# A change to a kernel

A Trainium2 kernel in raw Bass. Each change is traced through the code before it is run; then its result is given, and at the end why.

## The inputs

The reference program's inputs, by name, type and shape:

~~~text
x: float32 [2, 512, 1024]
ctx_4096: float32 [2, 1024, 1024]
g_xattn: float32 [2]
g_ffn: float32 [2]
L0_xattn_x1_scale: float32 [1]
L0_xattn_x1_zp: float32 [1]
L0_xattn_x2_scale: float32 [1]
L0_xattn_x2_zp: float32 [1]
L0_ffn_W_org: float32 [1024, 1024]
L0_ffn_lora_down: float32 [8, 1024, 64]
L0_ffn_lora_up: float32 [8, 64, 1024]
L0_ffn_lora_keys: float32 [8, 128]
L0_ffn_Wq: float32 [128, 1024]
L1_xattn_Wq: float32 [1024, 1024]
L1_xattn_Wk: float32 [1024, 256]
L1_xattn_Wv: float32 [1024, 256]
L1_xattn_Wo: float32 [1024, 1024]
L1_ffn_gate_w: float32 [1025, 3]
L1_ffn_gate_b: float32 [3]
L1_ffn_w1: float32 [3, 1024, 1024]
L1_ffn_b1: float32 [3, 1024]
L1_ffn_w2: float32 [3, 1024, 1024]
L1_ffn_b2: float32 [3, 1024]
~~~

## The kernel

This version passes the check below. Parts that the changes do not touch are left out, as marked.

~~~python
from contextlib import ExitStack
import numpy as np
import concourse.bass as bass
from concourse import mybir
F32 = mybir.dt.float32
BF16 = mybir.dt.bfloat16
I32 = mybir.dt.int32
ALU = mybir.AluOpType
ACT = mybir.ActivationFunctionType
AX = mybir.AxisListType
P = 128
B, S, D = 2, 512, 1024
SC = 1024
KT = D // P
TT = B * S // P
TB = S // P
# ... lines 17 to 20 left out
HEADS, KV_HEADS, HD = 32, 8, 32
REP = HEADS // KV_HEADS
KVD = KV_HEADS * HD
GROUPS = B * KV_HEADS
STEPS = REP * SC // P
EXPERTS, TOPK = 3, 2
SLOTS = B * TOPK
VISION = int(S * 0.3)
# ... lines 29 to 32 left out
WT_LAYOUT = [("kv", 4), ("down", 4), ("org", 8), ("up", 4), ("q", 8), ("o", 8)]
N_WT = sum(n for _, n in WT_LAYOUT)
WT_AT = {name: sum(n for _, n in WT_LAYOUT[:i]) for i, (name, _) in enumerate(WT_LAYOUT)}
# ... lines 36 to 38 left out
RING_E = 4
CHUNKS = [("T", 0, k) for k in range(KT)] + [("T", 1, 0), ("T", 1, 1)]
for _k in range(KT):
    CHUNKS += [("N", *divmod(2 * _k + j, KT)) for j in range(2)] + ([("T", 1, _k + 2)] if _k + 2 < KT else [])
RING = 6
CH0 = 2
# ... lines 45 to 64 stand in the diff
    return v[:, :].rearrange("p (k n) -> p k n", k=KT)
def xt_tile(xt, t, i):
    return per_tile(xt)[:, 4 * i:4 * i + 4, ds(t, P)]
def build(nc, x, ctx_nat, ctx_t, wts, lora_q, lora_keys, scalars, gate_w, w1, b1, w2, b2, out):
    with ExitStack() as ctx:
        def sb(name, shape, dt):
            return ctx.enter_context(nc.sbuf_tensor(name, shape, dt))
        def sem(name):
            return ctx.enter_context(nc.semaphore(name))
        X = sb("X", [P, TT * D], F32)
        XTh = sb("XTh", [P, KT * TT * P], BF16)
        XTl = sb("XTl", [P, KT * TT * P], BF16)
        R = [sb(f"R{i}", [P, KT * D], BF16) for i in range(6)]
        V = sb("V", [P, B * KT * KVD], F32)
        stage_w = [sb(f"stage_w{i}", [P, D], F32) for i in range(2)]
        stage_c = [sb(f"stage_c{i}", [P, D], F32) for i in range(2)]
        xn = [sb(f"xn{i}", [P, D], F32) for i in range(2)]
        identf = sb("identf", [P, P], F32)
        identb = sb("identb", [P, P], BF16)
        onesf = sb("onesf", [P, P], F32)
        onesb = sb("onesb", [P, P], BF16)
        zero = sb("zero", [P, 1], F32)
# ... lines 87 to 94 left out
        carrier = sb("carrier", [P, 1], F32)
        rterm = sb("rterm", [P, TT], F32)
        rowq = sb("rowq", [P, TT], F32)
        mean = sb("mean", [P, B, KT], F32)
        lq = sb("lq", [P, B], F32)
        keys = sb("keys", [P, E_LORA], F32)
# ... lines 101 to 109 stand in the diff
        b1t = sb("b1t", [P, EXPERTS * KT], F32)
        rowabs = sb("rowabs", [P, TT], F32)
        AM = sb("AM", [P, B, 2, TB], F32)
        AS = sb("AS", [P, B, 2], F32)
        rt = sb("rt", [P, B, 4], F32)
        rb = sb("rb", [P, B, EXPERTS], F32)
# ... lines 116 to 123 left out
        kv_h, kv_l = R[0][:, 0:half_r], R[0][:, half_r:]
        down_h, down_l = R[0][:, 0:half_r], R[0][:, half_r:]
        ct_h, ct_l = R[2], R[3]
        Q2 = [R[4], R[5]]
        XQ = XTl
        ring = [st[:, :] for st in stage_c] + [XTh[:, :].bitcast(F32)[:, i * D:(i + 1) * D] for i in range(RING - 2)]
        kb = [[R[1][:, b * half_r + i * 2 * SC:b * half_r + (i + 1) * 2 * SC] for i in range(2)] for b in range(B)]
        junk_q = R[1][:, half_r:half_r + D]
        CB = R[1][:, 0:half_r].bitcast(F32).rearrange("p (b n) -> p b n", b=B)
        org_h, org_l = R[2], R[3]
        up_h, up_l = R[1][:, 0:half_r], R[1][:, half_r:]
        HT_h, HT_l = R[4][:, 0:half_r], R[4][:, half_r:]
        LQW = R[5][:, 0:2 * KT * P].bitcast(F32)
# ... lines 137 to 147 stand in the diff
        rec, onat = xn[1][:, 0:S], xn[1][:, S:]
        w1_h, w1_l, w2_h, w2_l = R[0], R[1], R[2], R[3]
        hid = R[5][:, :].bitcast(F32)
        b2b = xn[0]
        eo = [xn[1][:, 0:HALF], xn[1][:, HALF:]]
        junk = V[:, 0:D // 2].bitcast(BF16)
        stage_e = stage_w + stage_c
        bank = [ctx.enter_context(nc.psum_tensor(f"bank{i}", [P, HALF], F32)) for i in range(8)]
        bank_b = [b[:, :].bitcast(BF16) for b in bank]
        k_scr = nc.dram_tensor("k_scr", [B, 2, KVD, SC], BF16, kind="Internal").ap()
        q_scr = nc.dram_tensor("q_scr", [KT, B, 2, P, S], BF16, kind="Internal").ap()
# ... lines 159 to 187 left out
        k_out = sem("k_out")
# ... lines 189 to 192 left out
        nat_mm = sem("nat_mm")
# ... lines 194 to 207 left out
        q_mm = sem("q_mm")
        q_hi = sem("q_hi")
        q_lo = sem("q_lo")
        q_out = [sem(f"q_out{i}") for i in range(4)]
        minus_row = sem("minus_row")
        qk_in = [sem(f"qk_in{i}") for i in range(3)]
        vs_done = sem("vs_done")
# ... lines 215 to 223 stand in the diff
        p_add = sem("p_add")
        one_mm = sem("one_mm")
        o_out = sem("o_out")
        sum_out = sem("sum_out")
        rec_done = sem("rec_done")
# ... lines 229 to 256 left out
        def _(sp):
            sp.dma_start(sc[:, :], scalars.to_broadcast([P, N_SC])).then_inc(const_in, 16)
            sp.dma_start(keys[:, :], lora_keys).then_inc(const_in, 16)
            sp.dma_start(gwf[:, :], gate_w).then_inc(const_in, 16)
            sp.dma_start(b1t[:, :], b1).then_inc(const_in, 16)
            def load_weights(first, count):
                for n in range(first, first + count):
                    if n >= 2:
                        sp.wait_ge(wt_done, n - 1)
                    sp.dma_start(stage_w[n % 2][:, :], wts[n]).then_inc(w_in[n % 2], 16)
            def load_context(count):
                for _ in range(count):
                    n = loaded[0]
                    loaded[0] += 1
                    if n >= RING:
                        sp.wait_ge(c_done, n - RING + 1)
                    kind, b, k = CHUNKS[n]
                    sp.dma_start(ring[n % RING], (ctx_t if kind == "T" else ctx_nat)[b, k]).then_inc(c_in[n % RING], 16)
            def load_x(t):
                sp.dma_start(X[:, t * D:(t + 1) * D], x[t]).then_inc(x_in[t], 16)
            loaded = [0]
            load_weights(WT_AT["kv"], 1)
            load_context(2)
            load_weights(WT_AT["kv"] + 1, 1)
# ... lines 281 to 283 left out
            load_weights(WT_AT["kv"] + 2, 1)
            load_context(1)
            load_x(2)
            load_weights(WT_AT["kv"] + 3, 1)
# ... lines 288 to 290 left out
            def keys_out(b):
                sp.wait_ge(k_lo, 4 * (b + 1))
                for part, src in enumerate(kb[b]):
                    sp.dma_start(k_scr[b, part].rearrange("(c p) s -> p c s", c=2),
                                 src.rearrange("p (c s) -> p c s", c=2)).then_inc(k_out, 16)
            load_context(RING)
            keys_out(0)
            load_context(len(CHUNKS) - loaded[0])
            load_weights(WT_AT["down"], 4)
            load_weights(WT_AT["org"], 2)
            keys_out(1)
            load_weights(WT_AT["org"] + 2, 4)
            sp.wait_ge(nat_mm, TT)
            sp.dma_start(LQW, lora_q).then_inc(lqw_in, 16)
            load_weights(WT_AT["org"] + 6, 2)
            load_weights(WT_AT["up"], 4)
            load_weights(WT_AT["q"], 8)
            def queries_out(b, c):
                sp.wait_ge(q_lo, KT * b + c + 1)
# ... lines 310 to 339 stand in the diff
                sp.reg_load(reg, idx[0:1, s:s + 1])
                return sp.snap(reg, min_val=0, max_val=EXPERTS - 1)
            def load_expert(n, w, e, first, last):
                for c in range(first, last):
                    if n + c - N_WT >= RING_E:
                        sp.wait_ge(wt_done, n + c - RING_E + 1)
                    sp.dma_start(stage_e[(n + c - N_WT) % RING_E][:, :],
                                 w[bass.ds(e, 1), c].rearrange("o p n -> (o p) n")).then_inc(expert_in(n + c)[0], 16)
            sp.wait_ge(wt_done, N_WT)
            sp.wait_ge(o_step, O_STEPS * GROUPS)
            sp.wait_ge(st_mm, STEPS * GROUPS)
            e = expert(0)
            load_expert(W1_N(0), w1, e, 0, KT)
            for s in range(SLOTS):
                load_expert(W1_N(s) + KT, w2, e, 0, RING_E)
                if s == 0:
                    sp.wait_ge(turned, 3 * TT - 1)
                else:
                    sp.wait_ge(eo_done, 2 * TB * s)
                sp.dma_start(b2b[:, :], b2[bass.ds(e, 1), :].to_broadcast([P, D])).then_inc(b2_in, 16)
# ... lines 360 to 363 left out
            sp.wait_ge(x_out, 16 * TT)
        @block.gpsimd
        def _(pool):
            pool.memset(zero[:, :], 0.0).then_inc(made, 1)
            pool.memset(identf[:, :], 0.0).then_inc(made, 1)
            pool.memset(onesf[:, :], 1.0).then_inc(made, 1)
            pool.wait_ge(made, 3)
            pool.affine_select(out=identf[:, :], in_=identf[:, :], compare_op=ALU.not_equal, fill=1.0, base=0,
                               pattern=[[-1, P]], channel_multiplier=1).then_inc(made, 1)
            def split(n, stage, hi, lo):
                pool.wait_ge(w_in[stage], 16 * ((n - stage) // 2 + 1) if isinstance(n, int) else 8 * n - 8 * stage + 16)
                pool.tensor_tensor(hi, stage_w[stage][:, :], zero[:, :].to_broadcast([P, D]), ALU.add).then_inc(wt_hi, 1)
                pool.wait_ge(wt_hi, n + 1)
                pool.tensor_tensor(lo, stage_w[stage][:, :], hi, ALU.subtract).then_inc(wt_done, 1)
            def split_group(name, hi, lo):
                first, count = WT_AT[name], dict(WT_LAYOUT)[name]
                with pool.Fori(0, count // 2) as i:
                    for j in range(2):
                        at_col = bass.ds(i * (2 * D) + j * D, D)
                        split(first + 2 * i + j, j, hi[:, at_col], lo[:, at_col])
            split_group("kv", kv_h, kv_l)
            pool.wait_ge(kv_step, B * KT)
            split_group("down", down_h, down_l)
            split_group("org", org_h, org_l)
            pool.wait_ge(k_out, 64)
            pool.wait_ge(x_pre, TT)
            split_group("up", up_h, up_l)
            pool.wait_ge(h_mm, B * JT)
# ... lines 392 to 405 stand in the diff
                    pool.wait_ge(pv_mm, KT * (g - 1))
                b, kv = divmod(g, KV_HEADS)
                src = V[:, b * KT * KVD:(b + 1) * KT * KVD].rearrange("p (t n) -> p t n", t=KT)
                pool.tensor_copy(VS[g % 2].rearrange("p (t n) -> p t n", t=KT), src[:, :, ds(kv, HD)]).then_inc(vs_done, 1)
            def divide(g):
                b, kv = divmod(g, KV_HEADS)
                cols = slice(kv * D + b * S, kv * D + (b + 1) * S)
                if g > 0:
                    pool.wait_ge(o_step, O_STEPS * g)
                pool.wait_ge(rec_done, 4 * (g + 1))
                pool.tensor_tensor(onat, o_raw[g % 2], rec, ALU.mult).then_inc(o_step, 1)
                pool.wait_ge(o_step, O_STEPS * g + 1)
# ... lines 418 to 426 stand in the diff
                    if 4 * g + j >= 2:
                        pool.wait_ge(one_mm, 4 * g + j - 1)
# ... lines 429 to 437 stand in the diff
            for n in range(N_WT, N_WT + 2 * KT * SLOTS):
                hi, lo = ((w1_h, w1_l), (w2_h, w2_l))[(n - N_WT) // KT % 2]
                cols = ds((n - N_WT) % KT, D)
                pool.wait_ge(ew_hi, n - N_WT + 1)
                pool.tensor_tensor(lo[:, cols], stage_e[(n - N_WT) % RING_E][:, :], hi[:, cols],
                                   ALU.subtract).then_inc(wt_done, 1)
        @block.tensor
        def _(pe):
# ... lines 446 to 489 left out
            def turn_quantised(t):
                if t >= 4:
                    pe.wait_ge(xq_t, t - 3)
                for k in range(KT):
                    mm = pe.transpose(bank_b[t % 4][:, k * P:(k + 1) * P], XQ[:, t * D + k * P:t * D + (k + 1) * P],
                                      identb[:, :])
# ... lines 496 to 506 left out
            def turn_behind(n, par, mean_too=False):
                pe.wait_ge(xn_done, TT + n + 1)
                pe.wait_ge(t_lo, 2 * n)
                for k in range(KT):
                    mm = pe.transpose(bank[4 + k // 4][:, (k % 4) * P:(k % 4 + 1) * P], xn[par][:, k * P:(k + 1) * P],
                                      identf[:, :])
                if mean_too:
                    for k in range(KT):
                        c = (n // TB) * KT + k
                        mm = pe.matmul(bank[6][:, c:c + 1], xn[par][:, k * P:(k + 1) * P], onesf[:, 0:1],
# ... lines 517 to 520 left out
            for t in range(TT):
# ... lines 522 to 528 left out
                mm.then_inc(nat_mm, 1)
# ... lines 530 to 539 left out
            def lora_hidden(u):
                b, j = divmod(u, JT)
                if u >= 4:
                    pe.wait_ge(h_lo, u - 3)
                for k in range(KT):
                    mm = triple([bank[u % 4][:, :]], down_h[:, k * ER + j * P:k * ER + (j + 1) * P],
                                down_l[:, k * ER + j * P:k * ER + (j + 1) * P],
                                [XTh[:, k * D + b * S:k * D + (b + 1) * S]], [XTl[:, k * D + b * S:k * D + (b + 1) * S]],
                                k == 0, k == KT - 1)
                mm.then_inc(h_mm, 1)
            pe.wait_ge(wt_done, WT_AT["org"])
# ... lines 551 to 560 left out
            def token_tile(m, t, par, w_h, w_l, lora):
                pe.wait_ge(x_up, 2 * (m - 1))
                outs = [bank[2 * par][:, :], bank[2 * par + 1][:, :]]
                for k in range(KT):
                    cols = bass.ds(k * D + t * P, P)
# ... lines 566 to 569 left out
                if lora:
                    for j in range(JT):
                        cols = bass.ds(j * D + t * P, P)
# ... lines 573 to 576 left out
                mm.then_inc(nat_mm, 1)
# ... lines 578 to 589 left out
            def query_item(item):
                b, c = divmod(item, KT)
                if item >= 4:
                    pe.wait_ge(q_lo, item - 3)
                for k in range(KT):
                    w, r = slice(k * D + c * P, k * D + (c + 1) * P), slice(b * S + k * D, b * S + k * D + S)
                    mm = triple([bank[Q_BANKS[item % 4]][:, :]], q_h[:, w], q_l[:, w], [XTh[:, r]], [XTl[:, r]],
                                k == 0, k == KT - 1)
                mm.then_inc(q_mm, 1)
            def first_queries():
                pe.wait_ge(wt_done, WT_AT["o"])
                pe.wait_ge(t_lo, 2 * (TT + TB))
                for item in range(Q_EARLY):
                    query_item(item)
            pe.wait_ge(h_lo, B * JT)
            pe.wait_ge(wt_done, WT_AT["q"])
            token_phase(TT, org_h, org_l, True, before_last=first_queries)
            pe.wait_ge(x_up, 4 * TT)
            def score_step(u):
                g, n = divmod(u, STEPS)
                h, qt, kh = n // 8, n // 2 % 4, n % 2
                if u >= 3:
# ... lines 612 to 624 stand in the diff
                                   start=first, stop=last)
                return mm
            def weigh(g, kt):
                pe.wait_ge(exp_done, STEPS * g + REP * (kt + 1))
                if kt == 0:
                    pe.wait_ge(vs_done, g + 1)
                    if g > 0:
                        pe.wait_ge(o_out, g)
                over_keys(bank[5], VS[g % 2][:, kt * HD:(kt + 1) * HD], PB[kt % 4], kt == 0,
                          kt == KT - 1).then_inc(pv_mm, 1)
            def total(g, j):
# ... lines 636 to 638 left out
                over_keys(bank[6], onesf[:, 0:HD], PS[j % 2], j == 0, j == KT // 2 - 1).then_inc(one_mm, 1)
            def loaded(g):
                pe.wait_ge(qk_in[g % 3], 96 * (g // 3 + 1))
            def group(g):
                for t in range(STEPS):
                    kt, h = divmod(t, REP)
                    for u in scores_at(STEPS * g + t):
# ... lines 646 to 661 stand in the diff
                        elif g > 0:
                            weigh(g - 1, KT - 1)
                    if t % 8 == 2:
                        if t > 10:
                            total(g, t // 8 - 2)
                        elif g > 0:
                            total(g - 1, KT // 2 - 2 + t // 8)
# ... lines 669 to 679 stand in the diff
            for g in range(GROUPS):
                group(g)
            def output_tile(t):
                m = 2 * TT + t
                pe.wait_ge(x_up, 2 * (m - 1))
                outs = [bank[2 * (t % 2)][:, :], bank[2 * (t % 2) + 1][:, :]]
# ... lines 686 to 691 left out
                mm.then_inc(nat_mm, 1)
# ... lines 693 to 708 left out
            pe.wait_ge(o_step, O_STEPS * KV_HEADS)
            pe.wait_ge(s_max, STEPS * GROUPS)
            output_tile(0)
            total(GROUPS - 1, KT // 2 - 2)
            weigh(GROUPS - 1, KT - 1)
            total(GROUPS - 1, KT // 2 - 1)
# ... lines 715 to 721 stand in the diff
                turn(t - 1)
            pe.wait_ge(o_step, O_STEPS * GROUPS)
            output_tile(TB)
            turn(TB - 1)
            output_tile(TB + 1)
            gate_logits(0)
# ... lines 728 to 731 left out
            def hidden_tile(s, b, f):
                pe.wait_ge(act_done, KT * s + (f - 3))
                for k in range(KT):
                    if f == 0:
                        pe.wait_ge(wt_done, W1_N(s) + (k + 1))
                    cols = bass.ds(b * S + k * D, S)
# ... lines 738 to 744 left out
            def second_layer(s):
                for i in range(TB):
                    if not isinstance(s, int) or s > 0 or i >= 2:
                        pe.wait_ge(eo_done, 2 * TB * s + (2 * i - 2))
                    elif i == 0:
# ... lines 750 to 753 left out
                    for f in range(KT):
# ... lines 755 to 757 left out
                        cols = slice(f * S + i * P, f * S + (i + 1) * P)
# ... lines 759 to 763 left out
            for k in range(KT):
                pe.wait_ge(wt_done, W1_N(0) + k + 1)
                for f in range(4):
# ... lines 767 to 769 left out
                    mm = triple([bank[f][:, :]], w1_h[:, w], w1_l[:, w], [XTh[:, k * D:k * D + S]],
                                [XTl[:, k * D:k * D + S]], k == 0, k == KT - 1)
# ... lines 772 to 787 left out
        def _(act):
# ... lines 789 to 791 left out
            def chunk(n):
                kind, b, k = CHUNKS[n]
                act.wait_ge(c_in[n % RING], 16 * (n // RING + 1))
                if kind == "T":
                    if b == 1:
                        act.wait_ge(kv_step, k + 1)
                    act.activation(ct_h[:, k * D:(k + 1) * D], ring[n % RING], ACT.Copy).then_inc(c_act, 1)
# ... lines 799 to 804 left out
            def scale_x(t):
                act.wait_ge(xn_done, t + 1)
                act.activation(xn[t % 2][:, :], xn[t % 2][:, :], ACT.Identity, bias=sc[:, SC_Z1:SC_Z1 + 1],
                               scale=rs1[:, 0:1]).then_inc(xq_sc, 1)
            def row_sum(t):
# ... lines 810 to 812 left out
                act.activation(junk_q, XQ[:, t * D:(t + 1) * D], ACT.Copy, accum_out=rowq[:, t:t + 1]).then_inc(rowq_done, 1)
            def kv_out(b):
                act.wait_ge(kv_step, KT * (b + 1))
                for i in range(4):
                    act.activation(kb[b][0][:, i * HALF:(i + 1) * HALF], bank[i][:, :], ACT.Copy).then_inc(k_hi, 1)
                for i in range(2):
                    at_v = b * KT * KVD + i * HALF
                    act.activation(V[:, at_v:at_v + HALF], bank[4 + i][:, :], ACT.Copy).then_inc(v_act, 1)
# ... lines 821 to 835 left out
            for t in range(TT):
                act.wait_ge(xq_turned, t + 1)
                act.activation(per_tile(XTh)[:, :, t * P:(t + 1) * P],
                               bank_b[t % 4].rearrange("p (k n) -> p k n", k=KT), ACT.Copy).then_inc(xq_t, 1)
            def normalise(n, t, par, sums):
                root(n + TT, par)
                if sums:
                    act.wait_ge(xn_done, TT + n + 1)
                    act.wait_ge(abs_done, t + 1)
                    act.activation(junk, xn[par][:, :], ACT.Abs, accum_out=rowabs[:, t:t + 1]).then_inc(abs_done, 1)
                act.wait_ge(turned, n + 1)
                for i in range(2):
                    act.activation(xt_tile(XTh, t, i), bank[4 + i][:, :].rearrange("p (k n) -> p k n", k=4),
                                   ACT.Copy).then_inc(t_hi, 1)
# ... lines 850 to 855 left out
            act.activation(coef[0:1, 1, :], coef[0:1, 2, :], ACT.Exp, scale=float(K_LORA) ** -0.5).then_inc(co_exp, 1)
            act.wait_ge(cv_done, 2)
            for u in range(B * JT):
                b, j = divmod(u, JT)
                act.wait_ge(h_mm, u + 1)
# ... lines 861 to 869 stand in the diff
                    act.wait_ge(o_step, O_STEPS * (g - 2) + 1)
                act.activation(o_raw[g % 2], bank[5][:, :], ACT.Copy).then_inc(o_out, 1)
            def sums_out(g):
                act.wait_ge(one_mm, 4 * (g + 1))
                if g > 0:
                    act.wait_ge(rec_done, 4 * g)
                act.activation(p_sum, bank[6][:, :], ACT.Copy).then_inc(sum_out, 1)
            def exp_group(g):
                for t in range(STEPS):
                    kt, h = divmod(t, REP)
                    act.wait_ge(st_mm, STEPS * g + t + 1)
# ... lines 881 to 900 stand in the diff
                act.activation(qb_h[:, (item % 4) * S:(item % 4 + 1) * S], bank[Q_BANKS[item % 4]][:, :],
                               ACT.Copy).then_inc(q_hi, 1)
            for g in range(GROUPS):
                exp_group(g)
            outputs_out(GROUPS - 1)
            sums_out(GROUPS - 1)
            act.wait_ge(vs_done, GROUPS)
# ... lines 908 to 910 left out
            for s in range(SLOTS):
# ... lines 912 to 914 left out
                for e, func in enumerate((ACT.Tanh, ACT.Gelu, ACT.Silu)):
                    with act.If_eq(reg, e):
                        for f in range(KT):
# ... lines 918 to 920 left out
                            act.activation(hid[:, f * S:(f + 1) * S], bank[f % 4][:, :], func,
                                           bias=b1t[:, e * KT + f:e * KT + f + 1]).then_inc(act_done, 1)
                if s == 0:
                    act.wait_ge(rt_shifted, 1)
                    act.activation(G[:, :, :], L[:, :, :], ACT.Exp).then_inc(rt_exp, 1)
                if s % TOPK == TOPK - 1:
                    for t in range(b * TB, (b + 1) * TB):
                        act.wait_ge(x_fin, 2 * (TB * s + t - b * TB + 1))
                        act.dma_start(out[t], X[:, t * D:(t + 1) * D]).then_inc(x_out, 16)
        @block.vector
        def _(dve):
            dve.wait_ge(made, 4)
            dve.tensor_copy(identb[:, :], identf[:, :]).then_inc(madeb, 1)
# ... lines 934 to 939 left out
            dve.tensor_tensor(gwl[:, :], gwf[:, :], gwh[:, :], ALU.subtract).then_inc(qc_step, 1)
            dve.wait_ge(tg_done, 1)
            dve.tensor_tensor(qc[:, 0:1], sc[:, SC_S1:SC_S1 + 1], sc[:, SC_S2:SC_S2 + 1], ALU.mult).then_inc(qc_step, 1)
            dve.tensor_scalar(qc[:, 1:2], sc[:, SC_Z1:SC_Z1 + 1], -1.0, MID, ALU.mult, ALU.add).then_inc(qc_step, 1)
            dve.tensor_scalar(qc[:, 2:3], sc[:, SC_Z2:SC_Z2 + 1], -1.0, MID, ALU.mult, ALU.add).then_inc(qc_step, 1)
# ... lines 945 to 950 left out
            def chunk(n):
# ... lines 952 to 954 left out
                if kind == "T":
                    dve.tensor_tensor(ct_l[:, cols], ring[n % RING], ct_h[:, cols], ALU.subtract).then_inc(c_done, 1)
# ... lines 957 to 960 left out
            def statistics(n, xt, par):
# ... lines 962 to 969 left out
                dve.tensor_scalar(v[:, 0:1], mv[par][:, 1:2], EPS, None, ALU.add).then_inc(ln_step, 1)
            def apply(n, xt, par, free):
# ... lines 972 to 978 left out
                dve.tensor_scalar(v[:, 4:5], v[:, 3:4], -0.5, 1.5, ALU.mult, ALU.add).then_inc(ln_step, 1)
# ... lines 980 to 983 left out
                dve.tensor_scalar(xn[par][:, :], xt(None), mv[par][:, 0:1], v[:, 5:6], ALU.subtract,
                                  ALU.mult).then_inc(xn_done, 1)
            def clip_round(buf, dst, clip, n, done):
                dve.tensor_scalar(buf, buf, 0.0, QMAX, ALU.max, ALU.min).then_inc(clip, 1)
                dve.wait_ge(clip, n + 1)
                dve.tensor_scalar(dst, buf, MAGIC, MAGIC + MID, ALU.add, ALU.subtract).then_inc(done, 1)
# ... lines 990 to 992 left out
            def x_tile(t):
                return lambda h: X[:, t * D:(t + 1) * D] if h is None else X[:, t * D + h * HALF:t * D + (h + 1) * HALF]
            def quantise_x(t):
                dve.wait_ge(xq_sc, t + 1)
                clip_round(xn[t % 2][:, :], XQ[:, t * D:(t + 1) * D], xq_clip, t, xq_done)
            def kv_out(b):
# ... lines 999 to 1002 left out
                for i in range(4):
                    dve.wait_ge(k_hi, 4 * b + i + 1)
                    cols = slice(i * HALF, (i + 1) * HALF)
                    dve.tensor_tensor(kb[b][1][:, cols], bank[i][:, :], kb[b][0][:, cols], ALU.subtract).then_inc(k_lo, 1)
# ... lines 1007 to 1021 left out
            dve.tensor_scalar(rterm[:, :], rowq[:, :], qc[:, 5:6], qc[:, 4:5], ALU.add, ALU.mult).then_inc(rterm_done, 1)
            kv_out(1)
            dve.wait_ge(k_out, 32)
# ... lines 1025 to 1029 left out
            def lo_parts(n, t):
                for i in range(2):
                    dve.wait_ge(t_hi, 2 * n + (i + 1))
                    dve.tensor_tensor(xt_tile(XTl, t, i), bank[4 + i][:, :].rearrange("p (k n) -> p k n", k=4),
                                      xt_tile(XTh, t, i), ALU.subtract).then_inc(t_lo, 1)
            dve.wait_ge(rterm_done, 1)
            dve.wait_ge(cb_done, 4)
            for t in range(TT):
                xt = X[:, t * D:(t + 1) * D]
                dve.scalar_tensor_tensor(out=xt, in0=xt, scalar=rterm[:, t:t + 1], in1=CB[:, t // TB, :],
                                         op0=ALU.add, op1=ALU.add).then_inc(x_pre, 1)
                dve.wait_ge(x_pre, t + 1)
                dve.wait_ge(nat_mm, t + 1)
                for h in range(2):
                    xh = X[:, t * D + h * HALF:t * D + (h + 1) * HALF]
                    dve.scalar_tensor_tensor(out=xh, in0=bank[2 * (t % 2) + h][:, :], scalar=qc[:, 6:7], in1=xh,
                                             op0=ALU.mult, op1=ALU.add).then_inc(x_up, 1)
# ... lines 1047 to 1053 left out
            dve.tensor_scalar(mean[:, :, :].rearrange("p b k -> p (b k)"), bank[6][:, 0:B * KT], 1.0 / S, None,
# ... lines 1055 to 1060 left out
            def over_e(col):
                return coefs[0:1, col:col + B].rearrange("p (b o) -> p b o", o=1).to_broadcast([1, B, E_LORA])
            dve.tensor_reduce(coefs[0:1, 0:B], s5, AX.X, ALU.max).then_inc(co_step, 1)
            dve.wait_ge(co_step, 2)
            dve.tensor_tensor(c3[2], s5, over_e(0), ALU.subtract).then_inc(co_step, 1)
            dve.wait_ge(co_exp, 1)
            dve.tensor_reduce(coefs[0:1, B:2 * B], c3[1], AX.X, ALU.add).then_inc(co_step, 1)
# ... lines 1068 to 1076 left out
            for u in range(B * JT):
                b, j = divmod(u, JT)
                cols = slice(j * D + b * S, j * D + (b + 1) * S)
                dve.wait_ge(h_hi, u + 1)
                dve.scalar_tensor_tensor(out=HT_l[:, cols], in0=bank[u % 4][:, :], scalar=cvec[:, u:u + 1],
                                         in1=HT_h[:, cols], op0=ALU.mult, op1=ALU.subtract).then_inc(h_lo, 1)
            def token_phase(m0, gain, sums):
                with dve.Fori(0, TT // 2) as i:
                    for j in range(2):
                        t, m = 2 * i + j, 2 * i + (m0 + j)
                        dve.wait_ge(nat_mm, m + 1)
                        for h in range(2):
                            xh = X[:, bass.ds(t * D + h * HALF, HALF)]
                            dve.scalar_tensor_tensor(out=xh, in0=bank[2 * j + h][:, :], scalar=gain, in1=xh,
                                                     op0=ALU.mult, op1=ALU.add).then_inc(x_up, 1)
# ... lines 1092 to 1096 left out
                        normalise(m + TT, lambda h, t=t: X[:, bass.ds(t * D, D)] if h is None
                                  else X[:, bass.ds(t * D + h * HALF, HALF)], j, free)
                        lo_parts(m, t)
            token_phase(TT, tg[:, 2:3], False)
            def invert(g, quarter):
                cols = slice(quarter * S // 4, (quarter + 1) * S // 4)
                if quarter == 0:
                    dve.wait_ge(sum_out, g + 1)
                    if g > 0:
                        dve.wait_ge(o_step, O_STEPS * (g - 1) + 1)
                dve.reciprocal(rec[:, cols], p_sum[:, cols]).then_inc(rec_done, 1)
            def maximum(u):
# ... lines 1109 to 1141 stand in the diff
                m = 2 * TT + t
                dve.wait_ge(nat_mm, m + 1)
                for h in range(2):
                    xh = X[:, t * D + h * HALF:t * D + (h + 1) * HALF]
                    dve.scalar_tensor_tensor(out=xh, in0=bank[2 * (t % 2) + h][:, :], scalar=tg[:, 1:2], in1=xh,
                                             op0=ALU.mult, op1=ALU.add).then_inc(x_up, 1)
# ... lines 1148 to 1150 left out
                def free():
# ... lines 1152 to 1154 left out
                    elif t == 1:
                        dve.wait_ge(o_step, O_STEPS * GROUPS)
                    else:
                        dve.wait_ge(st_mm, STEPS * GROUPS)
                apply(m + TT, x_tile(t), t % 2, free)
            def last_reciprocals():
                for quarter in range(4):
                    invert(GROUPS - 1, quarter)
# ... lines 1163 to 1167 left out
            def absolute_sums(b):
# ... lines 1169 to 1175 left out
                dve.tensor_tensor(AM[:, b, 1, :], rowabs[:, tiles], AM[:, b, 0, :], ALU.subtract).then_inc(am_done, 1)
            def choose_experts(b):
                tiles = slice(b * TB, (b + 1) * TB)
                dve.wait_ge(as_mm, b + 1)
                nxt(dve.tensor_reduce(AS[:, b, :], bank[7][:, b * 2 * TB:(b + 1) * 2 * TB].rearrange("p (a t) -> p a t", t=TB),
                                      AX.X, ALU.add))
                nxt(dve.tensor_scalar(rt[:, b, 0:1], AS[:, b, 0:1], 1.0 / (VISION * D), 1e-8, ALU.mult, ALU.add))
                nxt(dve.reciprocal(rt[:, b, 1:2], rt[:, b, 0:1]))
                nxt(dve.tensor_scalar(rt[:, b, 2:3], AS[:, b, 1:2], 1.0 / ((S - VISION) * D), None, ALU.mult))
                nxt(dve.tensor_tensor(rt[:, b, 3:4], rt[:, b, 2:3], rt[:, b, 1:2], ALU.mult))
                nxt(dve.scalar_tensor_tensor(out=rb[:, b, :], in0=sc[:, SC_GL:SC_GL + EXPERTS], scalar=rt[:, b, 3:4],
                                             in1=sc[:, SC_GB:SC_GB + EXPERTS], op0=ALU.mult, op1=ALU.add))
                dve.wait_ge(lg_mm, b + 1)
                nxt(dve.tensor_tensor(L[:, tiles, :],
                                      bank[6][:, b * TB * EXPERTS:(b + 1) * TB * EXPERTS].rearrange("p (t e) -> p t e", e=EXPERTS),
                                      rb[:, b:b + 1, :].to_broadcast([P, TB, EXPERTS]), ALU.add))
# ... lines 1192 to 1196 left out
                nxt(dve.tensor_tensor(r[3], r[0], r[2], ALU.subtract))
                nxt(dve.tensor_scalar(r[3], r[3], 1.0, None, ALU.add))
                nxt(dve.tensor_tensor(r[4], r[1], r[2], ALU.add))
                for j in range(TOPK):
                    nxt(dve.tensor_scalar(r[5], r[3], float(j), None, ALU.is_equal))
                    nxt(dve.tensor_scalar(r[6], r[4], float(j), 2.0, ALU.is_equal, ALU.mult))
                    nxt(dve.tensor_tensor(idxf[0:1, b, j:j + 1], r[5], r[6], ALU.add))
                dve.tensor_copy(idx[0:1, b * TOPK:(b + 1) * TOPK], idxf[0:1, b, :]).then_inc(idx_done, 1)
            def over_experts(v):
                return v.rearrange("p (t o) -> p t o", o=1).to_broadcast([P, TT, EXPERTS])
            def shift_scores():
                nxt(dve.tensor_reduce(rv[:, 0, :], L[:, :, :], AX.X, ALU.max))
                dve.tensor_tensor(L[:, :, :], L[:, :, :], over_experts(rv[:, 0, :]), ALU.subtract).then_inc(rt_shifted, 1)
            def expert_shares():
                dve.wait_ge(rt_exp, 1)
                nxt(dve.tensor_reduce(rv[:, 1, :], G[:, :, :], AX.X, ALU.add))
# ... lines 1213 to 1220 left out
                nxt(dve.tensor_tensor(rv[:, 7, :], rv[:, 5, :], rv[:, 6, :], ALU.add))
                nxt(dve.tensor_scalar(rv[:, 7, :], rv[:, 7, :], 1e-8, None, ALU.add))
# ... lines 1223 to 1226 left out
            def weight_hi(n):
                m = n - N_WT
                landed, count = expert_in(n)
                dve.wait_ge(landed, count)
                dve.tensor_copy((w1_h, w2_h)[m // KT % 2][:, ds(m % KT, D)], stage_e[m % RING_E][:, :]).then_inc(ew_hi, 1)
# ... lines 1232 to 1238 left out
            dve.wait_ge(pv_mm, KT * GROUPS)
            dve.wait_ge(p_add, KT // 2 * GROUPS)
# ... lines 1241 to 1249 left out
            for s in range(SLOTS):
                b, j = divmod(s, TOPK)
# ... lines 1252 to 1256 left out
                for f in range(KT):
                    if f + ahead < KT:
                        weight_hi(W1_N(s) + KT + f + ahead)
                    cols = slice(f * S, (f + 1) * S)
# ... lines 1261 to 1263 left out
                    dve.tensor_tensor(HT_l[:, cols], hid[:, cols], HT_h[:, cols], ALU.subtract).then_inc(e_lo, 1)
# ... lines 1265 to 1267 left out
                for i in range(TB):
# ... lines 1269 to 1275 left out
                    for h in range(2):
                        hc = slice(h * HALF, (h + 1) * HALF)
                        xh = X[:, t * D + h * HALF:t * D + (h + 1) * HALF]
# ... lines 1279 to 1281 left out
                        dve.tensor_tensor(eo[h], bank[4 + 2 * (i % 2) + h][:, :], b2b[:, hc], ALU.add).then_inc(eo_done, 1)
                        dve.wait_ge(eo_done, u + 1)
                        dve.scalar_tensor_tensor(out=xh, in0=eo[h], scalar=TV[:, j * TT + t:j * TT + t + 1], in1=xh,
                                                 op0=ALU.mult, op1=ALU.add).then_inc(x_fin, 1)
# ... lines 1286 to 1325 left out
~~~

## The check

Each version is built for the chip and then run in the instruction-level simulator with its race detector on. The run must end, and the outputs must be finite and agree with the reference within bounds. A version can fail by a data race, a semaphore race, a deadlock, NaN or inf, wrong values, a read of memory that it has not written, or a refusal by the build. The simulator fills memory that was never written with NaN and refuses most reads of bytes that still belong to an earlier tile. The race detector takes semaphore waits and drains, with what follows from them, as order. Queue order serves between TensorE's matmuls and transposes, except in the row-tile case below; on another engine it does not order a compute instruction's write after an earlier compute instruction's read, whatever the distance. It also counts as data races, when nothing orders them, two engines on one PSUM bank and 32-partition quadrant, reads included; two matmuls from different row tiles of one tiling mode into one bank and quadrant; and two Pool instructions in which different Q7 cores both read or both write the same 16 partitions, the cores being counted from each operand's start partition. A wait on an engine's compute instruction covers its earlier compute instructions. Most reads of SBUF or PSUM bytes last written under another tensor's name are refused, padding included.

## Change 1, to the kernel above

~~~diff
--- before.py
+++ after.py
@@ -45,20 +45,24 @@
 Q_BANKS = (6, 7, 2, 3)
 Q_S = 4
 Q_EARLY = 2
-Q_TURN = {7: 0, 10: 1, 12: 2, 15: 3}
+Q_TURN = 14
+Q_KEYS = 3
+LEAD = 12
+ROWS = REP * TB
+TURN_AT = 24
+ROW_LO_AT = 26
+T_BANKS = (2, 3, 4)
 def scores_in(item):
-    return range(3 * (item - Q_S), min(3 * (item - Q_S) + 3, STEPS)) if item >= Q_S else range(0)
-LEAD = 8
-EVERY = STEPS // LEAD
-TURN_AT = {17: 0, 19: 1, 26: 2}
-LAST_TURN = 0
-NM_AFTER_ADD = {0: (0, 1), 1: (2,), 2: (3,)}
+    n, count = B * KT - Q_S, STEPS + LEAD
+    return range(count * (item - Q_S) // n, count * (item - Q_S + 1) // n) if item >= Q_S else range(0)
 def scores_at(step):
-    if step < STEPS:
-        return range(STEPS + step + step // EVERY, STEPS + step + step // EVERY + 1 + (step % EVERY == EVERY - 1))
     return range(step + STEPS + LEAD, min(step + STEPS + LEAD + 1, GROUPS * STEPS))
 def s_bank(u):
-    return (0, 1, 5 if u < STEPS else 7)[u % 3]
+    return (0, 1, 5 if u < STEPS + LEAD else 7)[u % 3]
+def t_bank(g, t):
+    return T_BANKS[(t + (g + 1 < GROUPS and t > TURN_AT)) % 3]
+def turn_bank(g):
+    return T_BANKS[(TURN_AT + 1) % 3] if g > 0 else T_BANKS[2]
 def ds(i, n):
     return bass.ds(i * n, n)
 def per_tile(v):
@@ -101,9 +105,10 @@
         coef = sb("coef", [1, 4, B * E_LORA], F32)
         coefs = sb("coefs", [1, 8], F32)
         cvec = sb("cvec", [P, B * JT], F32)
-        mxp = sb("mxp", [P, REP, TB, 2], F32)
-        mxc = sb("mxc", [P, REP, TB], F32)
-        nm = sb("nm", [P, REP, TB, 2], BF16)
+        mxp = [sb(f"mxp{i}", [P, REP, TB, 2], F32) for i in range(2)]
+        mxc = sb("mxc", [P, ROWS], F32)
+        row_h = sb("row_h", [ROWS, P], BF16)
+        row_l = sb("row_l", [ROWS, P], BF16)
         gwf = sb("gwf", [P, KT * EXPERTS], F32)
         gwh = sb("gwh", [P, KT * EXPERTS], BF16)
         gwl = sb("gwl", [P, KT * EXPERTS], BF16)
@@ -137,11 +142,10 @@
         q_h, q_l = R[0], R[5]
         qb_h, qb_l = R[4][:, 0:half_r], R[4][:, half_r:]
         o_h, o_l = R[2], R[3]
-        PB = [R[i // 2][:, :].bitcast(F32)[:, (i % 2) * REP * S:(i % 2 + 1) * REP * S] for i in range(4)]
-        QS = [stage_c[1][:, :].bitcast(BF16)] + [R[5][:, i * REP * S:(i + 1) * REP * S] for i in range(2)]
-        KS = [xn[0][:, S:].bitcast(BF16)] + [R[5][:, 2 * REP * S + i * SC:2 * REP * S + (i + 1) * SC] for i in range(2)]
-        at = 2 * REP * S + 2 * SC
-        VS = [R[5][:, at + i * 2 * KT * HD:at + (i + 1) * 2 * KT * HD].bitcast(F32) for i in range(2)]
+        PB = [R[5 * (i // 2)][:, :].bitcast(F32)[:, (i % 2) * REP * S:(i % 2 + 1) * REP * S] for i in range(4)]
+        QS = [R[1][:, i * REP * S:(i + 1) * REP * S] for i in range(3)]
+        KS = [R[1][:, 3 * REP * S + i * SC:3 * REP * S + (i + 1) * SC] for i in range(2)] + [stage_c[1][:, 0:S].bitcast(BF16)]
+        VS = [stage_c[1][:, S + i * KT * HD:S + (i + 1) * KT * HD] for i in range(2)]
         PS = [R[4][:, :].bitcast(F32)[:, i * REP * S:(i + 1) * REP * S] for i in range(2)]
         o_raw = [stage_c[0][:, i * S:(i + 1) * S] for i in range(2)]
         p_sum = xn[0][:, 0:S]
@@ -215,9 +219,10 @@
         s_mm = sem("s_mm")
         s_max = sem("s_max")
         mx_done = sem("mx_done")
-        nm_step = sem("nm_step")
         nm_turned = sem("nm_turned")
-        nm_row = sem("nm_row")
+        row_hi = sem("row_hi")
+        row_lo = sem("row_lo")
+        row_in = sem("row_in")
         st_mm = sem("st_mm")
         exp_done = sem("exp_done")
         pv_mm = sem("pv_mm")
@@ -310,30 +315,43 @@
                 for part, src in enumerate((qb_h, qb_l)):
                     sp.dma_start(q_scr[c, bass.ds(b, 1), part].rearrange("o p s -> (o p) s"),
                                  src[:, (c % 4) * S:(c % 4 + 1) * S]).then_inc(q_out[c % 4], 16)
-            def group_in(g):
+            def keys_in(g):
                 b, kv = divmod(g, KV_HEADS)
-                if g >= 3:
-                    sp.wait_ge(st_mm, STEPS * (g - 2))
+                for row, part in ((0, 0), (32, 1), (64, 0)):
+                    sp.dma_start(KS[g % 3][row:row + HD, :],
+                                 k_scr[b, part, ds(kv, HD), :]).then_inc(qk_in[g % 3], 16)
+            def queries_in(g):
+                b, kv = divmod(g, KV_HEADS)
                 for row, part in ((0, 0), (32, 0), (64, 1)):
                     sp.dma_start(QS[g % 3][row:row + HD, :].rearrange("p (h s) -> p h s", h=REP),
                                  q_scr[kv, b, part].rearrange("(h d) s -> d h s", h=REP)).then_inc(qk_in[g % 3], 16)
-                for row, part in ((0, 0), (32, 1), (64, 0)):
-                    sp.dma_start(KS[g % 3][row:row + HD, :],
-                                 k_scr[b, part, ds(kv, HD), :]).then_inc(qk_in[g % 3], 16)
-            for b in range(B):
-                for c in range(KT):
-                    queries_out(b, c)
-                    if c % 2 == 1:
-                        load_weights(WT_AT["o"] + (b * KT + c) // 2, 1)
-                    if b == 0 and c == 1:
-                        sp.wait_ge(k_out, 16 * 2 * B)
-                        sp.wait_ge(q_out[0], 16 * 2)
-                        group_in(0)
+            def rows_in(g):
+                sp.wait_ge(row_lo, g + 1)
+                for row, src in ((96, row_h), (97, row_l)):
+                    sp.dma_start(QS[g % 3][row:row + 1, :].rearrange("o (r n) -> o r n", r=ROWS),
+                                 src[:, :]).then_inc(row_in, 16)
+            sp.wait_ge(k_out, 16 * 2 * B)
+            sp.wait_ge(nat_mm, 2 * TT)
+            for g in range(Q_KEYS):
+                keys_in(g)
+            for item in range(B * KT):
+                b, c = divmod(item, KT)
+                if item == Q_TURN:
+                    rows_in(0)
+                queries_out(b, c)
+                if c % 2 == 1:
+                    load_weights(WT_AT["o"] + item // 2, 1)
+                if item < Q_KEYS:
+                    sp.wait_ge(q_out[c], 16 * 2)
+                    queries_in(item)
             for slot in range(4):
                 sp.wait_ge(q_out[slot], 16 * 2 * B * KT // 4)
-            sp.wait_ge(q_mm, B * KT)
             for g in range(1, GROUPS):
-                group_in(g)
+                rows_in(g)
+                if g + 2 < GROUPS:
+                    sp.wait_ge(st_mm, STEPS * g)
+                    queries_in(g + 2)
+                    keys_in(g + 2)
             reg = sp.alloc_register("expert_sp")
             def expert(s):
                 sp.wait_ge(idx_done, s // TOPK + 1)
@@ -392,14 +410,6 @@
             pool.wait_ge(lq_mm, 1)
             split_group("q", q_h, q_l)
             pool.wait_ge(nat_mm, 2 * TT)
-            def max_parts(u):
-                m = u % REP
-                pool.wait_ge(mx_done, u + 1)
-                pool.wait_ge(nm_turned, u - REP + 1)
-                pool.tensor_tensor(nm[:, m, :, 0], mxc[:, m, :], zero[:, :].to_broadcast([P, TB]),
-                                   ALU.add).then_inc(nm_step, 1)
-                pool.wait_ge(nm_step, 2 * u + 1)
-                pool.tensor_tensor(nm[:, m, :, 1], mxc[:, m, :], nm[:, m, :, 0], ALU.subtract).then_inc(nm_step, 1)
             split_group("o", o_h, o_l)
             def stage_values(g):
                 if g >= 2:
@@ -418,9 +428,10 @@
                 pool.tensor_tensor(XTh[:, cols], onat, zero[:, :].to_broadcast([P, S]), ALU.add).then_inc(o_step, 1)
                 pool.wait_ge(o_step, O_STEPS * g + 2)
                 pool.tensor_tensor(XTl[:, cols], onat, XTh[:, cols], ALU.subtract).then_inc(o_step, 1)
-            pool.wait_ge(q_mm, B * KT)
             stage_values(0)
             stage_values(1)
+            for slot in range(4):
+                pool.wait_ge(q_out[slot], 16 * 2 * B * KT // 4)
             for g in range(GROUPS):
                 for j in range(KT // 2):
                     pool.wait_ge(exp_done, STEPS * g + 2 * REP * (j + 1))
@@ -429,9 +440,6 @@
                     pool.tensor_tensor(PS[j % 2], PB[2 * j % 4], PB[2 * j % 4 + 1], ALU.add).then_inc(p_add, 1)
                     if j == 0 and 1 <= g < GROUPS - 1:
                         stage_values(g + 1)
-                    if g + 1 < GROUPS:
-                        for h in NM_AFTER_ADD.get(j, ()):
-                            max_parts(REP * (g + 1) + h)
                     if g > 0 and j == (1 if g == GROUPS - 1 else KT // 2 - 1):
                         divide(g - 1)
             divide(GROUPS - 1)
@@ -612,13 +620,11 @@
                     pe.wait_ge(s_max, u - 2)
                 pe.matmul(bank[s_bank(u)][:, :], QS[g % 3][0:96, h * S + qt * P:h * S + (qt + 1) * P],
                           KS[g % 3][0:96, kh * HALF:(kh + 1) * HALF], start=True, stop=True).then_inc(s_mm, 1)
-            def max_row(g, h):
-                pe.wait_ge(nm_step, 2 * (REP * g + h + 1))
-                if REP * g + h > 0:
-                    pe.wait_ge(nm_row, REP * g + h)
-                for qt in range(TB):
-                    mm = pe.transpose(bank_b[4][96:98, qt * P:(qt + 1) * P], nm[:, h, qt, :], identb[:, :])
-                mm.then_inc(nm_turned, 1)
+            def max_rows(g):
+                pe.wait_ge(mx_done, g + 1)
+                if g > 0:
+                    pe.wait_ge(exp_done, STEPS * (g - 1) + TURN_AT - 1)
+                pe.transpose(bank[turn_bank(g)][0:ROWS, 0:P], mxc[:, :], identf[:, :]).then_inc(nm_turned, 1)
             def over_keys(out_bank, weights, probs, first, last):
                 for h in range(REP):
                     mm = pe.matmul(out_bank[h * HD:(h + 1) * HD, :], weights, probs[:, h * S:(h + 1) * S],
@@ -646,16 +652,17 @@
                         if u % STEPS == 0:
                             loaded(u // STEPS)
                         score_step(u)
-                    if t < REP:
-                        pe.wait_ge(nm_row, REP * g + t + 1)
-                    if STEPS * g + t >= 2:
-                        pe.wait_ge(exp_done, STEPS * g + t - 1)
-                    pe.matmul(bank[2 + t % 2][:, :], KS[g % 3][0:98, kt * P:(kt + 1) * P],
+                    if t == 0:
+                        pe.wait_ge(row_in, 32 * (g + 1))
+                    turning = g + 1 < GROUPS and t > TURN_AT
+                    if turning and t == TURN_AT + 3:
+                        pe.wait_ge(row_lo, g + 2)
+                    elif STEPS * g + t >= 3:
+                        pe.wait_ge(exp_done, STEPS * g + t - (1 if turning and t < TURN_AT + 3 else 2))
+                    pe.matmul(bank[t_bank(g, t)][:, :], KS[g % 3][0:98, kt * P:(kt + 1) * P],
                               QS[g % 3][0:98, h * S:(h + 1) * S], start=True, stop=True).then_inc(st_mm, 1)
-                    if g > 0 and t == LAST_TURN:
-                        max_row(g, REP - 1)
-                    if g + 1 < GROUPS and t in TURN_AT:
-                        max_row(g + 1, TURN_AT[t])
+                    if g + 1 < GROUPS and t == TURN_AT:
+                        max_rows(g + 1)
                     if t % 4 == 2:
                         if t > 4:
                             weigh(g, t // 4 - 1)
@@ -669,11 +676,12 @@
             for item in range(Q_EARLY, B * KT):
                 if item == Q_S:
                     pe.wait_ge(t_lo, 4 * TT)
-                    loaded(0)
                 for n in scores_in(item):
+                    if n % STEPS == 0:
+                        loaded(n // STEPS)
                     score_step(n)
-                if item in Q_TURN:
-                    max_row(0, Q_TURN[item])
+                if item == Q_TURN:
+                    max_rows(0)
                 query_item(item)
             pe.wait_ge(q_lo, B * KT)
             pe.wait_ge(minus_row, 3)
@@ -715,7 +723,6 @@
             output_tile(1)
             pe.wait_ge(o_out, GROUPS)
             pe.wait_ge(sum_out, GROUPS)
-            pe.wait_ge(nm_row, REP * GROUPS)
             turn(0)
             for t in range(2, TB):
                 output_tile(t)
@@ -861,9 +868,11 @@
                 act.activation(HT_h[:, j * D + b * S:j * D + (b + 1) * S], bank[u % 4][:, :], ACT.Copy,
                                scale=cvec[:, u:u + 1]).then_inc(h_hi, 1)
             normalise_all(TT, False)
-            def row_out(g, h):
-                act.wait_ge(nm_turned, REP * g + h + 1)
-                act.activation(QS[g % 3][96:98, h * S:(h + 1) * S], bank_b[4][96:98, 0:S], ACT.Copy).then_inc(nm_row, 1)
+            def row_out(g):
+                act.wait_ge(nm_turned, g + 1)
+                if g > 0:
+                    act.wait_ge(row_in, 32 * g)
+                act.activation(row_h[:, :], bank[turn_bank(g)][0:ROWS, 0:P], ACT.Copy).then_inc(row_hi, 1)
             def outputs_out(g):
                 act.wait_ge(pv_mm, KT * (g + 1))
                 if g >= 2:
@@ -881,20 +890,18 @@
                     if h == 0 and KT * g + kt >= 4:
                         act.wait_ge(pv_mm, KT * g + kt - 3)
                         act.wait_ge(p_add, (KT * g + kt - 4) // 2 + 1)
-                    act.activation(PB[kt % 4][:, h * S:(h + 1) * S], bank[2 + t % 2][:, :], ACT.Exp,
+                    act.activation(PB[kt % 4][:, h * S:(h + 1) * S], bank[t_bank(g, t)][:, :], ACT.Exp,
                                    scale=float(HD) ** -0.5).then_inc(exp_done, 1)
-                    if g > 0 and t == LAST_TURN:
-                        row_out(g, REP - 1)
-                    if g + 1 < GROUPS and t in TURN_AT:
-                        row_out(g + 1, TURN_AT[t])
+                    if g + 1 < GROUPS and t == TURN_AT:
+                        row_out(g + 1)
                     if g > 0 and t == 3:
                         outputs_out(g - 1)
                     if g > 0 and t == 12:
                         sums_out(g - 1)
             act.wait_ge(nat_mm, 2 * TT)
             for item in range(B * KT):
-                if item in Q_TURN:
-                    row_out(0, Q_TURN[item])
+                if item == Q_TURN:
+                    row_out(0)
                 act.wait_ge(q_mm, item + 1)
                 if item >= 4:
                     act.wait_ge(q_out[item % 4], 32 * (item // 4))
@@ -1109,33 +1116,39 @@
                 head, n = divmod(u, 8)
                 m = head % REP
                 dve.wait_ge(s_mm, u + 1)
-                dve.tensor_reduce(mxp[:, m, n // 2, n % 2:n % 2 + 1], bank[s_bank(u)][:, :],
+                if n == 0 and m == 0 and head >= 2 * REP:
+                    dve.wait_ge(mx_done, head // REP - 1)
+                dve.tensor_reduce(mxp[head // REP % 2][:, m, n // 2, n % 2:n % 2 + 1], bank[s_bank(u)][:, :],
                                   AX.X, ALU.max).then_inc(s_max, 1)
-                if n == 7:
+                if u % STEPS == STEPS - 1:
+                    g = u // STEPS
                     dve.wait_ge(s_max, u + 1)
-                    if head >= REP:
-                        dve.wait_ge(nm_step, 2 * (head - REP + 1))
-                    dve.tensor_reduce(mxc[:, m, :], mxp[:, m, :, :], AX.X, ALU.max).then_inc(mx_done, 1)
-                    if head < REP:
-                        dve.wait_ge(mx_done, head + 1)
-                        dve.tensor_copy(nm[:, m, :, 0], mxc[:, m, :]).then_inc(nm_step, 1)
-                        dve.wait_ge(nm_step, 2 * head + 1)
-                        dve.tensor_tensor(nm[:, m, :, 1], mxc[:, m, :], nm[:, m, :, 0],
-                                          ALU.subtract).then_inc(nm_step, 1)
-            dve.memset(KS[0][96:98, :], -1.0).then_inc(minus_row, 1)
+                    if g > 0:
+                        dve.wait_ge(nm_turned, g)
+                    dve.tensor_reduce(mxc[:, :], mxp[g % 2][:, :, :, :].rearrange("p h t k -> p (h t) k"),
+                                      AX.X, ALU.max).then_inc(mx_done, 1)
+            def row_lows(g):
+                dve.wait_ge(row_hi, g + 1)
+                if g > 0:
+                    dve.wait_ge(row_in, 32 * g)
+                dve.tensor_tensor(row_l[:, :], bank[turn_bank(g)][0:ROWS, 0:P], row_h[:, :],
+                                  ALU.subtract).then_inc(row_lo, 1)
+            for ks in KS:
+                dve.memset(ks[96:98, :], -1.0).then_inc(minus_row, 1)
             for item in range(B * KT):
                 for n in scores_in(item):
                     maximum(n)
+                if item == Q_TURN:
+                    row_lows(0)
                 cols = slice((item % 4) * S, (item % 4 + 1) * S)
                 dve.wait_ge(q_hi, item + 1)
                 dve.tensor_tensor(qb_l[:, cols], bank[Q_BANKS[item % 4]][:, :], qb_h[:, cols], ALU.subtract).then_inc(q_lo, 1)
-            dve.wait_ge(q_mm, B * KT)
-            for ks in KS[1:]:
-                dve.memset(ks[96:98, :], -1.0).then_inc(minus_row, 1)
             for g in range(GROUPS):
                 for t in range(STEPS):
                     for u in scores_at(STEPS * g + t):
                         maximum(u)
+                    if g + 1 < GROUPS and t == ROW_LO_AT:
+                        row_lows(g + 1)
                     if g > 0 and t >= STEPS // 2 and t % 4 == 2:
                         invert(g - 1, t // 4 - 4)
             def output_norm(t, after_statistics):
~~~

### Trace

1. Hunks in order.
- Constants: `Q_TURN` becomes an integer, `LEAD` 12, new `ROWS` = 16, `T_BANKS` = (2,3,4), `t_bank`, `turn_bank`, a new `scores_in`.
- Buffers: two `mxp`, `mxc` [128,16], `row_h`/`row_l` [16,128] bf16. `PB` moves to R[0] and R[5], `QS` to R[1], `KS` to R[1] and `stage_c[1]`, `VS` to `stage_c[1]`.
- Semaphores: `nm_step` and `nm_row` go; `row_hi`, `row_lo`, `row_in` come.
- SP: `keys_in`, `queries_in`, `rows_in`. Pool: `max_parts` goes and PS now waits on `q_out`.
- PE: `max_rows`, three banks for transposed scores. ACT: `row_out`. DVE: one reduction per group, `row_lows`, earlier `minus_row` memsets.

2. Layout. `QS` takes 3·2048 columns of R[1] and two `KS` take 2·1024, in all 8192 = KT·D, exact. `stage_c[1]` has 1024 fp32: KS[2] in 0:512, VS in 512:768 and 768:1024. No overlap. Growth is 128 − 64 + 512 = 576 bytes per partition; the total cannot be formed because declarations are left out.

3. Could R[1] still be read as `up_h`/`up_l` when the keys land? SP has `sp.wait_ge(nat_mm, 2 * TT)` before `keys_in(0)`, and nat_mm 16 closes the last token tile. DVE reaches the memsets after `token_phase(TT, ...)`, whose last wait on nat_mm is also 16. `stage_c[1]` was a context ring slot, consumed long before that. Pool has the same nat_mm wait before `stage_values(0)`. Rows 96:98 (memset) and 0:96 (DMA) are disjoint. Closed.

4. `PB` over `q_h` = R[0] and `q_l` = R[5]: ACT's first exp waits st_mm 1, and PE issues that matmul after all 16 query items; a wait on it covers them. `PS` over `qb_h`/`qb_l` in R[4]: Pool waits each q_out slot to 16·2·16/4 = 128, four items of two DMAs. Closed.

5. DMA of the rows. Source `src[:, :]` is [16,128]; destination `"o (r n) -> o r n"` is [1,16,128]. Element counts are equal and inner runs are both 128; only a size-1 leading dimension differs. Does the builder accept that? The Trainium skill does not say, and it stays a small risk. Addressing is sound: the source steps partitions in its dim 0, and the destination stays on one partition. Content: mxc column is h·4+qt, so row r lands at columns r·128 = h·512+qt·128, the index the score uses. KS rows 96:98 are −1, so the product subtracts hi + lo of the maximum.

6. Prologue counts. `scores_in` gives 44·(item−4)//12: item 4 runs 0..2, item 12 runs 29..32, item 14 runs 36..39, item 15 runs 40..43. Score 31 comes at item 12, so mx_done 1 exists before `max_rows(0)` at item 14. `loaded(1)` is called at n=32; queries 0, 1, 2 are loaded after items 0, 1, 2 with `q_out[c]` at 32, before SP issues any later increment of that slot.
Could item 14 lock? SP waits row_lo 1 there; DVE makes it before its q_lo of item 14, ACT's row_hi comes before its q_hi 14, and PE's transpose before query 14. PE's own query wait is q_lo 11. No cycle. Bank 4 was last read by DVE under t_lo, and PE waited t_lo 4·TT at item 4.

7. Score banks. Scores below 44 use 0,1,5, later ones 0,1,7. u=44 takes bank 7 in group 0 after `pe.wait_ge(q_lo, B * KT)`, so queries are out. Bank 5 last holds u=41; `weigh(0,0)` comes at t=6, after u=50 waited s_max 48. Closed.

8. Transposed-score banks in a turning group. t=22 uses 3, t=23 uses 4, t=24 uses 2. `max_rows(g+1)` writes bank 3 after exp_done 32g+23, covering t=22. t=25 uses 4 and waits 32g+24 (t=23 out). t=26 uses 2 and waits 32g+25 (t=24 out). t=27 uses 3 and waits row_lo g+2, which follows row_hi. t=28 uses 4 and waits 32g+26 (t=25). t=29, 30, 31 use 2, 3, 4 and wait 27, 28, 29. Next group t=0 uses 2, prior user t=29, waits 32g+30; t=1 and t=2 likewise fit. Group 0 has its turn in bank 4; first reuse at t=2 follows row_in 32, hence row_lo 1. The last group keeps plain t%3.

9. ACT and DVE both read the turn bank. Could they collide? DVE waits `row_hi, g + 1`, ACT's completed copy, so the reads are separated. The PSUM page makes reads against reads a collision too, and this wait closes it.

10. Reuse of the small buffers. mxp[g%2] is rewritten after mx_done g−1, which is the reduction of g−2. mxc waits nm_turned g. row_h waits row_in 32g on ACT, row_l the same on DVE. Is `row_in` racy with two DMAs sharing it? Next increments need row_lo of the following group, itself after row_in of this one, so every full count is unique. qk_in[g%3] gets 96 per group and is reissued only after st_mm of the group that had that slot.

11. Steady state, group g. Score of group g+1's end is u=32g+63, at t=19; transpose at 24; DVE `row_lows` at 26; PE needs it at 27. DVE's t=26 maximum needs only an already issued score. ACT's `row_out` follows its exp 24. Group g+2 is needed at t=20; SP loads it after st_mm 32g and rows_in(g), both past. For g=15 nothing turns; scores stop at 511. No cycle.

12. WAR on QS and KS: queries_in(g+2) fills slot (g−1)%3 after st_mm 32g, the last read of group g−1; its score reads came earlier on PE. rows_in(g) replaces group g−3's rows, already finished.

13. The tail. Is VS in `stage_c[1]` read after the expert load? SP waits all o_step; divide(15) follows rec_done, sum_out and ACT's outputs_out with pv_mm 128. `hid` over R[5] now hits PB: ACT passed pv_mm 128, and sums_out's one_mm follows the totals; the lines of `total` that wait p_add are left out. R[0] and R[1] are guarded by DVE's pv_mm and p_add waits, then ew_hi for Pool. output_tile(1) on banks 2,3 and `turn(0)` on bank 4 follow `weigh(GROUPS - 1, KT - 1)`, which waits exp_done 512, so dropping nm_row is harmless.

14. Weighing. No fault was found. The riskiest new access is the max transpose into bank 3 at t=24 and the reuse at t=27, closed by `pe.wait_ge(row_lo, g + 2)`. What remains is the builder's view of the [1,16,128] against [16,128] DMA and the unseen lines. The forecast is that the check is passed.

Verdict before the run: it passes the check (chance of passing: 83 in 100).

### Result

The version passed the check. It also gave the right result on a Trainium2 chip.

## Why change 1 passed

A near version failed with a data race:

~~~text
PsumBankConflict: PSUM bank conflict (core 0): Activation READ(bank2) and the earlier PE WRITE(bank2) both use PSUM bank 2, partitions 0-31, and nothing orders them: the earlier instruction is PE instruction #2208 and engine Activation is only synchronized with PE instructions through #2206.
Prior Instruction I-3720 :  PE Matmult wait:S[exp_done]>=1 out=[dt.float32@bank2_set:[[512, 128], [1, 512]]] in=[dt.bfloat16@R1_set+1536:[[8192, 98], [1, 512]], dt.bfloat16@R1_set+6144:[[8192, 98], [1, 128]]] start_tensor_calc=True stop_tensor_calc=True tile_size=(128, 128) tile_position=(0, 0)  update:S[st_mm]++1
[cut]
~~~

From that version to this one:

~~~diff
--- before.py
+++ after.py
@@ -891,5 +891,5 @@
                         act.wait_ge(pv_mm, KT * g + kt - 3)
                         act.wait_ge(p_add, (KT * g + kt - 4) // 2 + 1)
-                    act.activation(PB[kt % 4][:, h * S:(h + 1) * S], bank[2 + t % 2][:, :], ACT.Exp,
+                    act.activation(PB[kt % 4][:, h * S:(h + 1) * S], bank[t_bank(g, t)][:, :], ACT.Exp,
                                    scale=float(HD) ** -0.5).then_inc(exp_done, 1)
                     if g + 1 < GROUPS and t == TURN_AT:
~~~

The change most easily breaks where the transposed scores rotate over three banks. PE writes `bank[t_bank(g, t)]` and waits only for `exp_done` at `STEPS * g + t - 2`, or one more just after the turn. That wait protects the matmul only if ACT's exp reads the same bank: `bank[t_bank(g, t)][:, :], ACT.Exp`. Then the bank's previous user, three steps back, is covered; after t=24 the extra step covers the shifted order, and at t=27 `row_lo` frees bank 3.

The near version left ACT on `bank[2 + t % 2]`. The message's PE matmul waits `S[exp_done]>=1`, reads query columns from R1+1536 (h=3) and writes bank 2: group 0, t=3. The ACT read is likely the exp of t=2, which under the old formula takes bank 2 (2 + 2 % 2), while its scores were written to bank 4. Its `st_mm` wait of 3 reaches PE #2206; the t=3 matmul is #2208. The exp of t=2 would also use the wrong scores (not run).

The deciding rule is in the message and in the PSUM page: two engines on one bank and quadrant need an ordering. The page adds that such a collision is a hardware error with mostly wrong reads; the near version has no chip run.

The trace in hindsight. Step 8 decided it: bank by bank, its waits recount correctly, t=22 to t=31 and into the next group. It took for granted that ACT's exp reads `t_bank(g, t)` and never quoted that line, the one on which the near version fails. Step 2's 576 bytes, step 6's score ranges and step 11's t=19 and t=20 also recount correctly. The result settles step 5's doubt about the [16,128] to [1,16,128] DMA, and the space total that step 2 could not form. Step 13 rested partly on left-out lines of `total`.

To carry over. When a change moves a PSUM rotation from two banks to three, evaluate the bank expression at both the PE write and the ACT read for several steps, and check that each write's wait covers the last read of that same bank.
